# A change to a kernel

A Trainium2 kernel in raw Bass. Each change is traced through the code before it is run; then its result is given, and at the end why.

## The inputs

From the reference program:

~~~python
kernel_name = 'mk_gnn_ffn_d1_gnn_r64_172ed7'
~~~

The reference program's inputs, by name, type and shape:

~~~text
x: float32 [128, 768]
src: int32 [4096]
dst: int32 [4096]
L0_gnn_W1: float32 [768, 6144]
L0_gnn_a_src1: float32 [8, 768]
L0_gnn_a_dst1: float32 [8, 768]
L0_gnn_b1: float32 [6144]
L0_gnn_W2: float32 [6144, 768]
L0_gnn_a_src2: float32 [1, 768]
L0_gnn_a_dst2: float32 [1, 768]
L0_gnn_b2: float32 [768]
L0_ffn_Wg: float32 [768, 8]
L0_ffn_bg: float32 [8]
L0_ffn_W1: float32 [8, 768, 3072]
L0_ffn_b1: float32 [8, 3072]
L0_ffn_W2: float32 [8, 3072, 768]
L0_ffn_b2: float32 [8, 768]
L0_ffn_Wv: float32 [768]
L0_ffn_bv: float32 []
L0_ffn_Wm: float32 [768]
L0_ffn_bm: float32 []
L0_ffn_Wo: float32 [2, 768]
L0_ffn_bo: float32 [768]
L0_ffn_bk_scale: float32 []
~~~

## The kernel

This version passes the check below. Parts that the changes do not touch are left out, as marked.

~~~python
import concourse.bass as bass
from concourse import mybir
from contextlib import ExitStack
P = 128
N = 128
D = 768
HEADS = 8
EDGES = 4096
EXPERTS = 8
HID = 3072
KT = D // P
HB = D // 2
QU = HID // D
CAP = 64
ROUNDS = EXPERTS
SLOTS = 8
GRAINS = 4
POOL_GRAIN = 2
VECTOR_GRAINS = (0, 1, 3)
KEEP = 12
EPS = 1e-5
VMAX = 3.0
FCLAMP = 10.0
NEG = -1e30
FAR = 1e18
CL = 8
CH = N // CL
BACK = 32
CP = BACK + CH
CHUNK_SCALE = 2.3 ** -CL
GROUP = 4
SMALL = 10
GNN_HALVES = 2 * 2 * HEADS
ROUND_HALVES = 2 * 2 * QU
EARLY = 3
ATONCE = 6
WARM = (6, 4, 9, 13, 2, 9, 4, 6, 4, 4)
UNITS = [("up", 0), ("up", 1), ("down", 0), ("up", 2), ("down", 1), ("up", 3), ("down", 2), ("down", 3)]
def gnn_moe_kernel(nc, x, src, dst, gw1, gas1, gad1, gb1, gw2, gas2, gad2, gb2,
                   wg, bg, w1, b1, w2, b2, wv, bv, wm, bm, wo, bo, bks, out):
    f32, f32r, bf16, i32 = mybir.dt.float32, mybir.dt.float32r, mybir.dt.bfloat16, mybir.dt.int32
    ALU, ACT = mybir.AluOpType, mybir.ActivationFunctionType
    AX = mybir.AxisListType.X
    V, S, G, T = nc.vector, nc.scalar, nc.gpsimd, nc.tensor
    ctx = ExitStack()
    with ctx:
        ctx.enter_context(nc.allow_non_contiguous_dma(reason="the gate's columns, 768 words each"))
        def sem(name):
            return ctx.enter_context(nc.semaphore(name))
        base = (nc.sbuf_base + 31) // 32 * 32
        ctx.enter_context(nc.sbuf_tensor("slab", [P, (nc.sbuf_usable_end - base - 64) // 4], f32))
        top = [base]
        def size(shape, dt):
            n = 2 if dt == bf16 else 4
            for s in shape[1:]:
                n *= s
            return (n + 31) // 32 * 32
        def place(name, shape, dt=f32):
            t = nc.alloc_sbuf_tensor_at(name, shape, dt, offset=top[0])
            top[0] += size(shape, dt)
            return t
        def region(tenants):
            first, end, got = top[0], top[0], []
            for tensors in tenants:
                top[0] = first
                got += [place(*t) for t in tensors]
                end = max(end, top[0])
            top[0] = end
            return got
# ... lines 70 to 73 left out
        (src_hot, dst_hot, early_rows, eluT, gathered, upper, biased, active, hidden,
         y_sb, ffn, place_now, place_T) = region([
             [("src_hot", [P, 8, P], bf16), ("dst_hot", [P, 8, P], bf16), ("early_rows", [1, 3, 2, D])],
             [("eluT", [P, HEADS * KT, P])],
             [("gathered", [P, KT, P], f32r), ("upper", [P, 2, D]), ("biased", [P, KT, CAP]),
              ("active", [P, KT, CAP]), ("hidden", [P, 2, KT, P], f32r), ("y_sb", [P, D]),
              ("ffn", [P, D]), ("place_now", [P, P]), ("place_T", [P, P])]])
        (rows, cf_w, cf_v, cf_t, cf_m, cf_mm, cf_s, cf_x, cf_n, cf_p, cf_b, cf_y, cf_th, cf_q, cf_r, cf_a,
         cf_d, cf_c, cf_g, cf_e, cf_f) = region([
             [("rows", [1, 2, D])],
             [("cf_w", [CP, CL + 2, 4 * (CL + 2)]), ("cf_v", [CP, CL]), ("cf_t", [CP, 4 * (CL + 2)]),
# ... lines 85 to 88 left out
              ("cf_f", [P, CL, 2])]])
        att_rows, annex0, wo_rows, wv_rows = region([
            [("att_rows", [P, 2, 2, D])],
            [("annex0", [P, 3, D])],
            [("wo_rows", [P, 2, D]), ("wv_rows", [P, 2, D])]])
        att2_rows, gb2_rows, annex1 = region([
            [("att2_rows", [P, 2, D]), ("gb2_rows", [P, 2, D])],
            [("annex1", [P, 3, D])]])
        x_sb = place("x_sb", [P, D])
        x1 = place("x1", [P, D])
        xc = place("xc", [P, D])
        xn = place("xn", [P, D])
        xT = place("xT", [P, KT, P])
# ... lines 102 to 129 left out
        bv_c = place("bv_c", [P, 1])
        bk_c = place("bk_c", [P, 1])
        minus_bk = place("minus_bk", [P, 1])
        half_pow = place("half_pow", [P, 1])
        alpha = place("alpha", [P, 2, HEADS])
# ... lines 135 to 165 left out
        ps = ctx.enter_context(nc.psum_tensor("ps", [P, 8, 512], f32))
        def col(i, n=1):
            return small[:, i:i + n]
        SUM, MEAN, VAR, RSTD, MX, SS, RS = 0, 1, 2, 3, 4, 12, 20
        TOPP, VSUM, VSLOT, SCORE, VCOL, SMAX, IDX = 28, 29, 30, 31, 32, 33, 34
        raw_in = [sem(f"raw_in{i}") for i in range(SLOTS)]
        annex_in = [sem(f"annex_in{i}") for i in range(2)]
        used = sem("used")
        x_in, edges_in, small_in = sem("x_in"), sem("edges_in"), sem("small_in")
        early_in = sem("early_in")
        row_in = sem("row_in")
        spread = sem("spread")
        iota_done, pool_ones = sem("iota_done"), sem("pool_ones")
        dve_step = sem("dve_step")
        consts = sem("consts")
        var_ready, rstd_ready = sem("var_ready"), sem("rstd_ready")
        xc_ready, xT_done = sem("xc_ready"), sem("xT_done")
        xT_first, xT_second = sem("xT_first"), sem("xT_second")
        xn_ready, pre_split = sem("xn_ready"), sem("pre_split")
        hot_ready, hot_used = sem("hot_ready"), sem("hot_used")
        bias_done, bias_ready = sem("bias_done"), sem("bias_ready")
        h_ready = sem("h_ready")
        alpha_used = sem("alpha_used")
        att_scores, att_shift, att_exp = sem("att_scores"), sem("att_shift"), sem("att_exp")
        att_prob, att_turned, att_ready = sem("att_prob"), sem("att_turned"), sem("att_ready")
        agg_done, elu_in, elu_exp, elu_ready = sem("agg_done"), sem("elu_in"), sem("elu_exp"), sem("elu_ready")
        h2_ready, out2_done = sem("h2_ready"), sem("out2_done")
        logit_done, gate_in, gate_exp = sem("logit_done"), sem("gate_in"), sem("gate_exp")
        onehot_ready, rank_done, hot_T_ready = sem("onehot_ready"), sem("rank_done"), sem("hot_T_ready")
        b2_ready = sem("b2_ready")
        route_ready, score_exp = sem("route_ready"), sem("score_exp")
        score_ready, score_turned, thr_ready, thr_done = (sem("score_ready"), sem("score_turned"),
                                                          sem("thr_ready"), sem("thr_done"))
        hi_ready, lo_ready, lo_pool = sem("hi_ready"), sem("lo_ready"), sem("lo_pool")
        upper_ready = sem("upper_ready")
        turned, biased_ready, gelu_done, hidden_ready = (sem("turned"), sem("biased_ready"),
                                                         sem("gelu_done"), sem("hidden_ready"))
        y_ready, scattered, ffn_added = sem("y_ready"), sem("scattered"), sem("ffn_added")
        place_ready, place_turned, place_T_ready = (sem("place_ready"), sem("place_turned"),
                                                    sem("place_T_ready"))
        gather_done, gathered_ready = sem("gather_done"), sem("gathered_ready")
        minus_ready, wo_scaled = sem("minus_ready"), sem("wo_scaled")
        last_dot, last_placed, last_scaled, x1_done = sem("last_dot"), sem("last_placed"), sem("last_scaled"), sem("x1_done")
        v_ready, v_turned = sem("v_ready"), sem("v_turned")
        cf_init, cf_ready, cf_moved = sem("cf_init"), sem("cf_ready"), sem("cf_moved")
        final_ready, out_done = sem("final_ready"), sem("out_done")
        def used_in(r, pos):
            return GRAINS * (2 * HEADS + 2 * QU * r + pos)
        annex = [annex0, annex1]
        def in_annex(i, first):
            return first and SLOTS + 2 <= i < SLOTS + 4
        def ring_slot(i, first):
            return i % SLOTS if first and i < SLOTS + 2 else (i - 2) % SLOTS
        def half_unit(i, first):
            return annex[i - SLOTS - 2][:, :, :] if in_annex(i, first) else raw[:, ring_slot(i, first), :, :]
        def landing(i, first):
            return annex_in[i - SLOTS - 2] if in_annex(i, first) else raw_in[ring_slot(i, first)]
        def landed(r, i, first):
            if in_annex(i, first):
                return 16
            late = 0 if first and i < SLOTS + 2 else 2
            return 16 * (GNN_HALVES // SLOTS + 2 * r + (i - late) // SLOTS + 1)
        def blocks(t):
            return t.rearrange("p (b c) -> p b c", b=2)
        block = ctx.enter_context(nc.Block())
        @block.sync
        def _(sp):
            def gnn_half(n):
                unit, half = n // 2, n % 2
                if unit < HEADS:
                    rows_ = gw1[half * 3 * P:(half + 1) * 3 * P, unit * D:(unit + 1) * D]
                else:
                    at = (unit - HEADS) * D + half * 3 * P
                    rows_ = gw2[at:at + 3 * P, :]
                return rows_.rearrange("(k p) c -> p k c", p=P)
            sp.dma_start(x_sb[:, :], x).then_inc(x_in, 16)
            for n in range(GNN_HALVES):
                if n >= SLOTS:
                    sp.wait_ge(used, 2 * (n - SLOTS + 1))
                sp.dma_start(raw[:, n % SLOTS, :, :], gnn_half(n)).then_inc(raw_in[n % SLOTS], 16)
                if n == 0:
                    for j, vectors in enumerate((gas1, gad1)):
                        sp.dma_start(early_rows[0:1, :, j, :], vectors[0:EARLY, :].unsqueeze(0)).then_inc(early_in, 16)
            def load_round(r, e, first=False):
                for i in range(ROUND_HALVES):
                    kind, q = UNITS[i // 2]
                    half = i % 2
                    if kind == "up":
                        view = w1[e, half * 3 * P:(half + 1) * 3 * P, q * D:(q + 1) * D]
                    else:
                        view = w2[e, q * D + half * 3 * P:q * D + (half + 1) * 3 * P, :]
                    if in_annex(i, first):
                        sp.wait_ge(alpha_used, HEADS + (0 if half == 0 else 2))
                    elif first and i < SLOTS:
                        sp.wait_ge(used, 2 * (GNN_HALVES + i - SLOTS + 1))
                    else:
                        unit = 2 * QU * r + (i - (SLOTS + 2 if beside_annex(r, i) else SLOTS)) // 2
                        if half == 0:
                            sp.wait_ge(lo_ready, 3 * unit + 2)
                        elif isinstance(r, int):
                            sp.wait_ge(lo_ready, 3 * unit + 3)
                            sp.wait_ge(lo_pool, unit + 1)
                        else:
                            sp.wait_ge(used, used_in(0, unit + 1))
                    sp.dma_start(half_unit(i, first),
                                 view.rearrange("(k p) c -> p k c", p=P)).then_inc(landing(i, first), 16)
            def beside_annex(r, i):
                return isinstance(r, int) and SLOTS + 4 <= ROUND_HALVES * r + i < 2 * SLOTS + 4
            load_round(0, 0, first=True)
            load_round(1, 1)
            with sp.Fori(2, ROUNDS) as r:
                load_round(r, r)
            sp.wait_ge(route_ready, 1)
            rounds = sp.value_load(route[0:1, 0:1], min_val=ROUNDS, max_val=ROUNDS + 1)
            expert = sp.value_load(route[0:1, 1:2], min_val=0, max_val=EXPERTS - 1)
            with sp.If(rounds > ROUNDS):
                load_round(ROUNDS, expert)
            sp.end_ifs()
            sp.wait_ge(final_ready, 1)
            sp.dma_start(out, xc[:, :]).then_inc(out_done, 16)
            sp.wait_ge(out_done, 16)
        @block.gpsimd
        def _(pool):
            pairs = [(gas1[h:h + 1, :], gad1[h:h + 1, :]) for h in range(HEADS)]
            pairs += [(gas2, gad2), (gb2, gb2), (wo[0:1, :], wo[1:2, :]), (wv, bo)]
            targets = [att2_rows, gb2_rows, wo_rows, wv_rows]
            def split_last(r, pos):
                pool.wait_ge(hi_ready, GRAINS * (2 * QU * r + pos) + POOL_GRAIN + 1)
                G.tensor_tensor(wlo[:, POOL_GRAIN, :, :], half_unit(2 * pos + 1, isinstance(r, int))[:, :, 0:HB],
                                whi[:, POOL_GRAIN, :, :].bitcast(f32), ALU.subtract).then_inc(lo_pool, 1)
# ... lines 296 to 301 left out
            def fetch(i, landed):
                for j in range(2):
                    pool.dma_start(places[i][:, j, :], pairs[i][j]).then_inc(landed, 16)
            for i in range(EARLY, ATONCE):
                fetch(i, row_in)
            pool.wait_ge(var_ready, 1)
            pool.wait_ge(pool_ones, 1)
            G.tensor_tensor(col(RSTD), col(VAR), half_pow[:, :], ALU.pow).then_inc(rstd_ready, 1)
            pool.wait_ge(early_in, 32)
            def spread_pair(i):
                if i >= EARLY:
                    pool.wait_ge(row_in, 32 * (max(i, HEADS - 1 if i >= ATONCE else ATONCE - 1) - EARLY + 1))
                if 2 <= i < HEADS:
                    pool.wait_ge(alpha_used, i - 1)
                target = att_rows[:, i % 2, :, :] if i < HEADS else targets[i - HEADS][:, :, :]
                n = 1 if i == HEADS + 1 else 2
                G.partition_broadcast(target[:, 0:n, :].rearrange("p a c -> p (a c)"),
                                      places[i][:, 0:n, :].rearrange("p a c -> p (a c)")).then_inc(spread, 1)
                following = {EARLY: (ATONCE, ATONCE + 1), ATONCE: (HEADS,)}.get(i, (i + 1,) if i >= HEADS else ())
                for later_pair in following:
                    if later_pair < len(pairs):
                        pool.wait_ge(spread, i + 1)
                        fetch(later_pair, row_in)
            for i in range(HEADS + 2):
                spread_pair(i)
            split_last(0, 0)
            pool.wait_ge(var_ready, 2)
            G.tensor_tensor(col(RSTD), col(VAR), half_pow[:, :], ALU.pow).then_inc(rstd_ready, 1)
            def round_(r, first=0, end=2 * QU):
                for pos in range(first, end):
                    split_last(r, pos)
            round_(0, first=1, end=2 * QU - 1)
            pool.wait_ge(lo_ready, 3 * (2 * QU - 2))
            spread_pair(HEADS + 2)
            round_(0, first=2 * QU - 1)
            spread_pair(HEADS + 3)
            pool.wait_ge(spread, len(pairs))
            G.memset(cf_w[:, 0:2, :], 0.0).then_inc(cf_init, 1)
            G.memset(cf_s[:, 0, :], 0.0).then_inc(cf_init, 1)
            G.memset(cf_d[:, :, 1], -1.0)
            pool.wait_ge(cf_init, 2)
            for at in range(2):
                for row, sign in ((0, 1.0), (1, 1.0), (2, -1.0), (3, -1.0)):
                    first = 4 * row + 2 * at + row % 2
                    G.memset(cf_w[:, at, first::16], sign)
            G.memset(cf_s[:, 0, 0:1], 1.0 / FAR)
            G.memset(cf_s[:, 0, 2:3], 1.0).then_inc(cf_init, 1)
            pool.wait_ge(route_ready, 1)
            rounds = pool.value_load(route[0:1, 0:1], min_val=ROUNDS, max_val=ROUNDS + 1)
            with pool.Fori(1, rounds) as r:
                round_(r)
            pool.wait_ge(last_scaled, 1)
            G.tensor_tensor(x1[:, :], x1[:, :], ffn[:, :], ALU.add).then_inc(x1_done, 1)
        @block.scalar
        def _(act):
            act.dma_start(edges_i[:, 0, :], src.rearrange("(p j) -> p j", p=P)).then_inc(edges_in, 16)
            act.dma_start(edges_i[:, 1, :], dst.rearrange("(p j) -> p j", p=P)).then_inc(edges_in, 16)
            for target, view in (
                    (gb1_rows[:, :], gb1.rearrange("(j p) -> j p", p=P)),
                    (b1_rows[:, 0, :], b1[0:4, :].rearrange("e (j p) -> (e j) p", p=P)),
                    (b1_rows[:, 1, :], b1[4:8, :].rearrange("e (j p) -> (e j) p", p=P)),
                    (b2_sb[:, :], b2),
                    (gate_w[:, :, 0:EXPERTS], wg.rearrange("(k p) e -> p k e", p=P)),
                    (gate_w[:, :, EXPERTS:EXPERTS + 1], wm.rearrange("(k p) e -> p k e", p=P)),
                    (gate_b[:, 0:EXPERTS], bg.to_broadcast([P, EXPERTS])),
                    (gate_b[:, EXPERTS:EXPERTS + 1], bm.to_broadcast([P, 1])),
                    (bv_c[:, :], bv.to_broadcast([P, 1])),
                    (bk_c[:, :], bks.to_broadcast([P, 1]))):
                act.dma_start(target, view).then_inc(small_in, 16)
            def split_high(r, pos, j):
                i, b = 2 * pos + j // 2, j % 2
                first = isinstance(r, int)
                if b == 0:
                    act.wait_ge(landing(i, first), landed(r, i, first))
                S.copy(whi[:, j, :, :], half_unit(i, first)[:, :, b * HB:(b + 1) * HB]).then_inc(hi_ready, 1)
            def take_head(h):
                act.wait_ge(used, GRAINS * (h + 1))
                b = 2 * (h % 2)
                S.activation(blocks(h_sb[:, h, :]), ps[:, b:b + 2, 0:HB], ACT.Identity,
                             scale=col(RSTD)).then_inc(h_ready, 1)
            def exponents(a, n):
                act.wait_ge(att_shift, a + 1)
                S.activation(att_p[:, 0:n, :], att_e[:, 0:n, :], ACT.Exp).then_inc(att_exp, 1)
            def elu_exponent(k):
                act.wait_ge(elu_in, k + 1)
                S.activation(elu_e[:, k % 2, :, :], elu_e[:, k % 2, :, :], ACT.Exp).then_inc(elu_exp, 1)
            act.wait_ge(rstd_ready, 1)
            for h in range(4):
                take_head(h)
            act.wait_ge(bias_done, 1)
# ... lines 392 to 410 left out
            act.wait_ge(used, GRAINS * 2 * HEADS)
            S.copy(blocks(h2_sb[:, :]), ps[:, 0:2, 0:HB]).then_inc(h2_ready, 1)
            act.wait_ge(att_shift, 3)
            S.activation(att_p[:, 0, :], att_e[:, 0, :], ACT.Exp, bias=col(MX)).then_inc(att_exp, 1)
# ... lines 415 to 417 left out
            S.activation(prob[:, :], prob[:, :], ACT.Exp)
            S.activation(col(SCORE), logit[:, EXPERTS:EXPERTS + 1], ACT.Exp, scale=-1.0).then_inc(gate_exp, 1)
            S.preload_act_table(ACT.Gelu_apprx_tanh)
            act.wait_ge(rank_done, 1)
            act.wait_ge(place_ready, 1)
            S.copy(place_T[:, :], ps[:, 7, 128:256]).then_inc(hot_T_ready, 1)
            def round_(r, first=False):
                def split_highs(pos, grains):
                    for j in grains:
                        act.wait_ge(used, used_in(r, pos - 1) + j + 1)
                        split_high(r, pos, j)
                def take_upper(q):
                    act.wait_ge(used, used_in(r, UNITS.index(("up", q)) + 1))
                    b = 2 * (q % 2)
                    S.copy(blocks(upper[:, q % 2, :]), ps[:, b:b + 2, 0:HB]).then_inc(upper_ready, 1)
                def gelu(q):
                    act.wait_ge(biased_ready, QU * r + q + 1)
                    S.activation(active[:, :, :], biased[:, :, :], ACT.Gelu_apprx_tanh).then_inc(gelu_done, 1)
                for pos, (kind, q) in enumerate(UNITS):
                    if first and pos == 0:
                        continue
                    split_highs(pos, range(1))
                    if pos >= 2 and UNITS[pos - 2][0] == "up":
                        gelu(UNITS[pos - 2][1])
                    split_highs(pos, range(1, 3))
                    if pos == 0:
                        take_y(r)
                    elif UNITS[pos - 1][0] == "up":
                        take_upper(UNITS[pos - 1][1])
                    split_highs(pos, range(3, GRAINS))
                    if first and pos == 1:
                        act.wait_ge(b2_ready, 1)
                        S.copy(blocks(ffn[:, :]), ps[:, 6:8, 0:HB]).then_inc(ffn_added, 1)
                    if pos == 2:
                        act.wait_ge(place_turned, r + 1)
                        S.copy(place_T[:, :], ps[:, 5, HB:512]).then_inc(place_T_ready, 1)
            def take_y(n):
                act.wait_ge(used, used_in(n, 0))
                S.copy(blocks(y_sb[:, :]), ps[:, 6:8, 0:HB]).then_inc(y_ready, 1)
            round_(0, first=True)
            act.wait_ge(route_ready, 1)
            rounds = act.value_load(route[0:1, 0:1], min_val=ROUNDS, max_val=ROUNDS + 1)
            with act.Fori(1, rounds) as r:
                round_(r)
            act.wait_ge(last_dot, 1)
            take_y(rounds)
            act.wait_ge(scattered, rounds)
            S.activation(blocks(ffn[:, :]), ps[:, 4:6, 0:HB], ACT.Identity, scale=col(TOPP)).then_inc(last_scaled, 1)
            act.wait_ge(spread, HEADS + 3)
            act.wait_ge(minus_ready, 1)
            S.activation(wo_rows[:, 0, :], wo_rows[:, 0, :], ACT.Identity, scale=bk_c[:, :])
            S.activation(wo_rows[:, 1, :], wo_rows[:, 1, :], ACT.Identity, scale=minus_bk[:, :]).then_inc(wo_scaled, 1)
        @block.vector
        def _(dve):
            steps = [0]
            def step(ins):
                steps[0] += 1
                ins.then_inc(dve_step, 1)
                dve.wait_ge(dve_step, steps[0])
            dve.wait_ge(iota_done, 2)
            V.tensor_copy(free_f[:, :], free_i[:, :])
            V.memset(ones[:, :], 1.0)
            V.memset(rank[:, EXPERTS + 1:EXPERTS + 2], 0.0)
            V.memset(hot_wide[:, EXPERTS:P], 0.0)
            step(V.tensor_copy(part_f[:, :], part_i[:, :]))
            V.tensor_scalar(later[:, :], free_f[:, :], part_f[:, :], None, ALU.is_gt)
            V.tensor_scalar(ident_b[:, :], free_f[:, :], part_f[:, :], None, ALU.is_equal)
            V.tensor_scalar(e8[:, :], free_f[:, 0:EXPERTS], -float(EXPERTS), None, ALU.add)
            for copy in range(2):
                V.tensor_scalar(slot_no[:, copy, :], free_f[:, 0:CAP], 1.0, None, ALU.add)
            step(V.tensor_scalar(ident[:, :], free_f[:, :], part_f[:, :], None, ALU.is_equal))
            V.tensor_tensor(fold[:, :], ident[:, 0:CAP], ident[:, CAP:2 * CAP], ALU.add).then_inc(consts, 1)
            def normalise(source, i):
                step(V.tensor_scalar(col(MEAN), col(SUM), 1.0 / D, None, ALU.mult))
                V.tensor_scalar(xc[:, :], source[:, :], col(MEAN), None, ALU.subtract).then_inc(xc_ready, 1)
                dve.wait_ge(xc_ready, i)
                step(V.tensor_tensor_reduce(out=xn[:, :], in0=xc[:, :], in1=xc[:, :], scale=1.0, scalar=0.0,
                                            op0=ALU.mult, op1=ALU.add, accum_out=col(SS)))
                V.tensor_scalar(col(VAR), col(SS), 1.0 / D, EPS, ALU.mult, ALU.add).then_inc(var_ready, 1)
            def take_xT(i):
                dve.wait_ge(xT_done, 2 * i - 1)
                V.tensor_copy(xT[:, 0:3, :].rearrange("p k t -> p (k t)"), ps[:, 5, 0:HB]).then_inc(xT_first, 1)
                if i == 1:
                    dve.wait_ge(xT_done, 2)
                    V.tensor_copy(xT[:, 3:KT, :].rearrange("p k t -> p (k t)"), ps[:, 6, 0:HB]).then_inc(xT_first, 1)
            dve.wait_ge(x_in, 16)
            step(V.reduce_sum(col(SUM), x_sb[:, :], AX))
            normalise(x_sb, 1)
            take_xT(1)
            dve.wait_ge(edges_in, 32)
            step(V.tensor_copy(edges_f[:, :, :], edges_i[:, :, :]))
            def hot_edges(c):
                if c:
                    dve.wait_ge(hot_used, c)
                for j, target in ((0, src_hot), (1, dst_hot)):
                    last = V.tensor_tensor(target[:, :, :], free_f[:, :].unsqueeze(1).to_broadcast([P, 8, P]),
                                           edges_f[:, j, 8 * c:8 * c + 8].unsqueeze(2).to_broadcast([P, 8, P]),
                                           ALU.is_equal)
                last.then_inc(hot_ready, 1)
            def take_counts():
                dve.wait_ge(hot_used, 4)
                V.tensor_copy(counts[:, :], ps[:, 7, 0:P])
                step(V.tensor_scalar(mask_bias[:, :], ps[:, 7, 0:P], 0.0, NEG, ALU.is_equal, ALU.mult))
            def head_alpha(h):
                dve.wait_ge(h_ready, h + 1)
                dve.wait_ge(spread, h + 1)
                for j in range(2):
                    dot = V.tensor_tensor_reduce(out=xc[:, :], in0=h_sb[:, h, :], in1=att_rows[:, h % 2, j, :],
                                                 scale=1.0, scalar=0.0, op0=ALU.mult, op1=ALU.add,
                                                 accum_out=alpha[:, j, h:h + 1])
                    if j == 0:
                        step(dot)
                dot.then_inc(alpha_used, 1)
                dve.wait_ge(alpha_used, h + 1)
            def attention(a, n, dst_alpha, turned_at):
                R = ps[:, 4, 0:n * P].rearrange("p (h s) -> p h s", h=n)
# ... lines 534 to 548 left out
            def split_low(r, pos, j):
                i, b = 2 * pos + j // 2, j % 2
                dve.wait_ge(hi_ready, GRAINS * (2 * QU * r + pos) + j + 1)
                V.tensor_tensor(wlo[:, j, :, :], half_unit(i, isinstance(r, int))[:, :, b * HB:(b + 1) * HB],
                                whi[:, j, :, :].bitcast(f32), ALU.subtract).then_inc(lo_ready, 1)
            def elu(k):
                shape = [P, 3, P]
                y, e = elu_y[:, k % 2, :, :], elu_e[:, k % 2, :, :]
                dve.wait_ge(agg_done, k + 1)
                if k >= 2:
                    dve.wait_ge(elu_ready, k - 1)
                step(V.tensor_tensor(y, ps[:, 5 + k % 2, 0:HB].rearrange("p (j t) -> p j t", j=3),
                                     gb1_T[:, 3 * k:3 * k + 3].unsqueeze(2).to_broadcast(shape), ALU.add))
                V.tensor_scalar(e, y, 0.0, None, ALU.min).then_inc(elu_in, 1)
                step(V.tensor_scalar(y, y, 0.0, None, ALU.max))
                if k % 8:
                    elu_out(k - 1)
            def elu_out(k):
                dve.wait_ge(elu_exp, k + 1)
                V.scalar_tensor_tensor(out=eluT[:, 3 * k:3 * k + 3, :], in0=elu_e[:, k % 2, :, :], scalar=-1.0,
                                       in1=elu_y[:, k % 2, :, :], op0=ALU.add, op1=ALU.add).then_inc(elu_ready, 1)
# ... lines 570 to 608 left out
            elu_out(7)
            dve.wait_ge(spread, HEADS + 2)
            V.tensor_tensor(x1[:, :], x_sb[:, :], gb2_rows[:, 0, :], ALU.add)
            attention(1, GROUP, alpha[:, 1, GROUP:2 * GROUP], ps[:, 4, 0:512])
            for k in range(8, 16):
# ... lines 614 to 617 left out
            dve.wait_ge(h2_ready, 1)
            dve.wait_ge(spread, HEADS + 1)
            for j in range(2):
                dot = V.tensor_tensor_reduce(out=xc[:, :], in0=h2_sb[:, :],
                                             in1=att2_rows[:, j, :], scale=1.0, scalar=0.0,
                                             op0=ALU.mult, op1=ALU.add, accum_out=alpha2[:, j, :])
                if j == 0:
                    dot.then_inc(alpha_used, 1)
# ... lines 626 to 635 left out
            dve.wait_ge(att_exp, 3)
            V.tensor_tensor_reduce(out=p, in0=p, in1=counts[:, :], scale=1.0, scalar=0.0, op0=ALU.mult,
                                   op1=ALU.add, accum_out=col(SS)).then_inc(att_prob, 1)
            dve.wait_ge(att_prob, 3)
            V.reciprocal(col(RS), col(SS))
# ... lines 641 to 643 left out
            dve.wait_ge(att_ready, 3)
            step(V.scalar_tensor_tensor(out=blocks(x1[:, :]), in0=ps[:, 2:4, 0:HB], scalar=col(RS),
                                        in1=blocks(x1[:, :]), op0=ALU.mult, op1=ALU.add, accum_out=col(SUM)))
            normalise(x1, 2)
            take_xT(2)
            dve.wait_ge(rstd_ready, 2)
            V.tensor_scalar(xn[:, :], xc[:, :], col(RSTD), None, ALU.mult).then_inc(xn_ready, 1)
            dve.wait_ge(logit_done, 1)
            step(V.scalar_tensor_tensor(out=logit[:, :], in0=ps[:, 7, 0:EXPERTS + 1], scalar=col(RSTD),
# ... lines 653 to 666 left out
            V.reduce_sum(route_f[:, 0:1], over[:, :], AX)
            step(V.tensor_tensor_reduce(out=best8[:, :], in0=over[:, :], in1=free_f[:, 0:EXPERTS], scale=1.0,
                                        scalar=0.0, op0=ALU.mult, op1=ALU.add, accum_out=route_f[:, 1:2]))
            step(V.tensor_scalar(route_f[:, 0:1], route_f[:, 0:1], float(ROUNDS), None, ALU.add))
            V.tensor_copy(route[:, :], route_f[:, :]).then_inc(route_ready, 1)
# ... lines 672 to 674 left out
            V.reciprocal(col(SCORE), col(SCORE)).then_inc(score_ready, 1)
            V.reciprocal(col(TOPP), col(SS))
            def take_gathered(r_done, bank):
                dve.wait_ge(gather_done, r_done)
                view = ps[:, bank, 0:HB].rearrange("p (k j) -> p k j", k=KT)
                V.tensor_copy(gathered[:, :, 0:CAP], view).then_inc(gathered_ready, 1)
                dve.wait_ge(gathered_ready, 2 * r_done - 1)
                V.tensor_tensor(gathered[:, :, CAP:P], view, gathered[:, :, 0:CAP].bitcast(f32),
                                ALU.subtract).then_inc(gathered_ready, 1)
# ... lines 684 to 689 left out
            V.max(top16[:, 8:16], score_row[:, 1, :]).then_inc(thr_ready, 1)
            dve.wait_ge(small_in, 16 * SMALL)
            V.tensor_scalar(minus_bk[:, :], bk_c[:, :], -1.0, None, ALU.mult).then_inc(minus_ready, 1)
            step(V.tensor_tensor_reduce(out=best8[:, :], in0=over[:, :], in1=rank[:, 0:EXPERTS], scale=1.0,
                                        scalar=0.0, op0=ALU.mult, op1=ALU.add, accum_out=rank[:, 8:9]))
            step(V.tensor_scalar(rank[:, 8:9], rank[:, 8:9], -float(CAP), None, ALU.add))
            step(V.tensor_tensor(b1_over[:, :, :], b1_T[:, 0:EXPERTS, :],
                                 over[:, :].unsqueeze(2).to_broadcast([P, EXPERTS, QU * KT]), ALU.mult))
            step(V.reduce_sum(b1_T[:, EXPERTS, :], b1_over[:, :, :].rearrange("p e j -> p j e"), AX))
            def take_threshold():
                dve.wait_ge(thr_done, 1)
                step(V.tensor_scalar(keep[:, :], col(SCORE), ps[:, 5, HB:HB + 1], None, ALU.is_ge))
                V.tensor_scalar(own_step[:, :], step_mask[:, :], keep[:, :], None, ALU.mult)
            def add_ffn(n):
                dve.wait_ge(scattered, n)
                dve.wait_ge(ffn_added, n)
                V.tensor_tensor(blocks(ffn[:, :]), ps[:, 4:6, 0:HB], blocks(ffn[:, :]),
                                ALU.add).then_inc(ffn_added, 1)
            def round_(r, first=False):
                def add_bias(q):
                    dve.wait_ge(turned, QU * r + q + 1)
                    V.tensor_tensor(biased[:, :, :], ps[:, 4, 0:HB].rearrange("p (k j) -> p k j", k=KT),
                                    b1_T[:, bass.ds(r, 1), q * KT:(q + 1) * KT].rearrange("p o k -> p (o k)")
                                    .unsqueeze(2).to_broadcast([P, KT, CAP]),
                                    ALU.add).then_inc(biased_ready, 1)
                def split_hidden(q):
                    dve.wait_ge(gelu_done, QU * r + q + 1)
                    V.tensor_copy(hidden[:, q % 2, :, 0:CAP], active[:, :, :]).then_inc(hidden_ready, 1)
                    dve.wait_ge(hidden_ready, 2 * (QU * r + q) + 1)
                    V.tensor_tensor(hidden[:, q % 2, :, CAP:P], active[:, :, :],
                                    hidden[:, q % 2, :, 0:CAP].bitcast(f32), ALU.subtract).then_inc(hidden_ready, 1)
                g0, g1, g3 = VECTOR_GRAINS
                for pos in range(2 * QU):
                    if first and pos == 0:
                        continue
                    split_low(r, pos, g0)
                    if pos >= 2 and UNITS[pos - 2][0] == "up":
                        split_hidden(UNITS[pos - 2][1])
                    split_low(r, pos, g1)
                    split_low(r, pos, g3)
                    if pos == 0:
                        add_ffn(r)
                    if pos >= 1 and UNITS[pos - 1][0] == "up":
                        add_bias(UNITS[pos - 1][1])
                    if pos == 3:
                        dve.wait_ge(place_turned, r + 1)
                        V.tensor_scalar(place_now[:, :], slot_no[:, :, :].rearrange("p a j -> p (a j)"),
                                        rank[:, bass.ds(r + 1, 1)], None, ALU.is_equal).then_inc(place_ready, 1)
                    if pos == 2 * QU - 1:
                        take_gathered(r + 2, 5)
                    if first and pos == 2 * QU - 1:
                        take_threshold()
            round_(0, first=True)
            dve.wait_ge(route_ready, 1)
            rounds = dve.value_load(route[0:1, 0:1], min_val=ROUNDS, max_val=ROUNDS + 1)
            with dve.Fori(1, rounds) as r:
                round_(r)
            dve.wait_ge(spread, HEADS + 4)
            dve.wait_ge(ffn_added, rounds)
            V.tensor_tensor_reduce(out=xc[:, :], in0=ffn[:, :], in1=wv_rows[:, 0, :], scale=1.0, scalar=0.0,
                                   op0=ALU.mult, op1=ALU.add, accum_out=col(VSUM))
            dve.wait_ge(small_in, 16 * SMALL)
            step(V.scalar_tensor_tensor(out=x1[:, :], in0=wv_rows[:, 1, :], scalar=bk_c[:, :], in1=x1[:, :],
                                        op0=ALU.mult, op1=ALU.add))
            step(V.scalar_tensor_tensor(out=x1[:, :], in0=ffn[:, :], scalar=col(TOPP), in1=x1[:, :], op0=ALU.mult,
                                        op1=ALU.add))
            dve.wait_ge(used, used_in(rounds, 0))
            V.tensor_tensor_reduce(out=blocks(xc[:, :]), in0=ps[:, 6:8, 0:HB], in1=blocks(wv_rows[:, 0, :]), scale=1.0,
                                   scalar=0.0, op0=ALU.mult, op1=ALU.add, accum_out=col(VSLOT)).then_inc(last_dot, 1)
            dve.wait_ge(last_placed, 1)
            step(V.scalar_tensor_tensor(out=col(VCOL), in0=ps[:, 3, 0:1], scalar=col(VSUM), in1=col(TOPP), op0=ALU.add,
                                        op1=ALU.mult))
            step(V.tensor_scalar(col(VCOL), col(VCOL), bv_c[:, :], VMAX, ALU.add, ALU.min))
            V.scalar_tensor_tensor(out=v_steps[:, :], in0=col(VCOL).to_broadcast([P, CL]), scalar=-VMAX,
                                   in1=step_mask[:, :], op0=ALU.max, op1=ALU.mult).then_inc(v_ready, 1)
            dve.wait_ge(cf_init, 3)
            dve.wait_ge(v_turned, 1)
            step(V.tensor_copy(cf_v[:, :], ps[0:CP, 2, 0:CL]))
            V.tensor_copy(cf_d[:, :, 0], cf_v[0:CH, :])
            for i in range(CL):
                n = 4 * (CL + 1 - i)
                step(V.tensor_tensor(cf_t[:, 0:n], cf_w[:, i + 1, 4:4 + n], cf_w[:, i, 0:n], ALU.subtract))
                step(V.scalar_tensor_tensor(out=cf_w[:, i + 2, 0:n], in0=cf_w[:, i + 1, 0:n],
                                            scalar=cf_v[:, i:i + 1], in1=cf_t[:, 0:n], op0=ALU.mult, op1=ALU.add))
            V.tensor_tensor(cf_m[:, :, :].rearrange("p c (a b) -> p c a b", a=2),
                            cf_w[:, CL:CL + 2, 0:8].unsqueeze(1).to_broadcast([CP, CH, 2, 8]),
                            own_chunk[:, :].unsqueeze(2).unsqueeze(3).to_broadcast([CP, CH, 2, 8]),
                            ALU.mult).then_inc(cf_ready, 1)
            dve.wait_ge(cf_moved, 1)
            step(V.tensor_copy(cf_mm[:, :, :], ps[0:2, 7, 0:16 * CH].rearrange("p (c m) -> p c m", c=CH)))
            for c in range(CH - 1):
                step(V.tensor_tensor(cf_x[:, :, :], cf_mm[:, c, :].rearrange("p (a b) -> p a b", a=4),
                                     cf_s[:, c, :].unsqueeze(1).to_broadcast([2, 4, 4]), ALU.mult))
                step(V.reduce_sum(cf_s[:, c + 1, :], cf_x[:, :, :], AX))
            step(V.tensor_reduce(cf_n[:, :], cf_s[:, :, :], AX, ALU.max, apply_absolute_value=True))
            step(V.reciprocal(cf_n[:, :], cf_n[:, :]))
            V.tensor_tensor(cf_s[:, :, :], cf_s[:, :, :], cf_n[:, :].unsqueeze(2).to_broadcast([2, CH, 4]),
                            ALU.mult).then_inc(cf_ready, 1)
            dve.wait_ge(cf_moved, 2)
            step(V.tensor_tensor(cf_p[:, :, :], ps[0:CP, 7, 0:4 * CH].rearrange("p (c m) -> p c m", c=CH),
                                 own_chunk[:, :].unsqueeze(2).to_broadcast([CP, CH, 4]), ALU.mult))
            step(V.reduce_sum(cf_b[:, :], cf_p[:, :, :].rearrange("p c m -> p m c"), AX))
            step(V.tensor_tensor(cf_y[:, :, :, :], cf_w[:, 1:CL + 2, 0:8].rearrange("p s (a b) -> p s a b", a=2),
                                 cf_b[:, :].unsqueeze(1).unsqueeze(1).to_broadcast([CP, CL + 1, 2, 4]), ALU.mult))
            step(V.reduce_sum(cf_th[:, :, :], cf_y[:, :, :, :], AX))
            tx, ty = cf_th[:, 1:CL + 1, :], cf_th[:, 0:CL, :]
            V.tensor_tensor(cf_q[:, 0, :, :], ty, ty, ALU.mult)
            V.tensor_tensor(cf_q[:, 1, :, :], tx, ty, ALU.mult)
            step(V.tensor_tensor(cf_q[:, 2, :, :], tx[:, :, ::-1], ty, ALU.mult))
            V.reduce_sum(cf_r[:, :], cf_q[:, 0, :, :], AX)
            V.reduce_sum(cf_a[:, :, 0], cf_q[:, 1, :, :], AX)
            step(V.tensor_tensor(cf_a[:, :, 1], cf_q[:, 2, :, 0], cf_q[:, 2, :, 1], ALU.subtract))
            step(V.reciprocal(cf_r[:, :], cf_r[:, :]))
            V.tensor_tensor(cf_a[:, :, :], cf_a[:, :, :], cf_r[:, :].unsqueeze(2).to_broadcast([CP, CL, 2]),
                            ALU.mult).then_inc(cf_ready, 1)
            dve.wait_ge(cf_moved, 3)
            step(V.tensor_tensor(cf_c[:, :, :], ps[0:CH, 7, 0:2 * CL].rearrange("p (j c) -> p j c", j=CL),
                                 cf_d[:, :, :], ALU.subtract))
            step(V.tensor_tensor(cf_g[:, :, :], cf_c[:, :, :], cf_c[:, :, :], ALU.mult))
            step(V.reduce_sum(cf_e[:, :], cf_g[:, :, :], AX))
            step(V.reciprocal(cf_e[:, :], cf_e[:, :]))
            V.tensor_tensor(cf_g[:, :, :], cf_c[:, :, :], cf_e[:, :].unsqueeze(2).to_broadcast([CH, CL, 2]),
                            ALU.mult).then_inc(cf_ready, 1)
            dve.wait_ge(cf_moved, 4)
            step(V.tensor_tensor(cf_f[:, :, :], ps[:, 7, 0:2 * CL].rearrange("p (j c) -> p j c", j=CL),
                                 own_step[:, :].unsqueeze(2).to_broadcast([P, CL, 2]), ALU.mult))
            step(V.reduce_sum(feats[:, :], cf_f[:, :, :].rearrange("p j c -> p c j"), AX))
            step(V.tensor_scalar(feats[:, :], feats[:, :], FCLAMP, -FCLAMP, ALU.min, ALU.max))
            dve.wait_ge(x1_done, 1)
            dve.wait_ge(wo_scaled, 1)
            step(V.scalar_tensor_tensor(out=x1[:, :], in0=wo_rows[:, 0, :], scalar=feats[:, 0:1], in1=x1[:, :],
                                        op0=ALU.mult, op1=ALU.add))
            V.scalar_tensor_tensor(out=xc[:, :], in0=wo_rows[:, 1, :], scalar=feats[:, 1:2], in1=x1[:, :],
                                   op0=ALU.mult, op1=ALU.add).then_inc(final_ready, 1)
        @block.tensor
        def _(pe):
            def turn_x(i):
                pe.wait_ge(xc_ready, i)
                for half in range(2):
                    for k in range(3):
                        c = (3 * half + k) * P
                        last = T.transpose(ps[:, 5 + half, k * P:(k + 1) * P], xc[:, c:c + P], ident[:, :])
                    last.then_inc(xT_done, 1)
            def stay_warm(n, bank=7):
                for _ in range(n):
                    T.matmul(ps[:, bank, 0:P], ident[:, :], ident[:, :], start=True, stop=True)
            pe.wait_ge(consts, 1)
            stay_warm(WARM[0])
            turn_x(1)
            stay_warm(WARM[1])
            def raw_ready(n):
                pe.wait_ge(raw_in[n % SLOTS], 16 * (n // SLOTS + 1))
            def head_up(h, halves=(0, 1)):
                if h >= 2 and 0 in halves:
                    pe.wait_ge(h_ready, h - 1)
                for half in halves:
                    n = 2 * h + half
                    raw_ready(n)
                    if n == 1:
                        pe.wait_ge(xT_first, 2)
                    for k in range(3):
                        for b in range(2):
                            last = T.matmul(ps[:, 2 * (h % 2) + b, 0:HB], xT[:, 3 * half + k, :],
                                            raw[:, n % SLOTS, k, b * HB:(b + 1) * HB],
                                            start=(n % 2 == 0 and k == 0), stop=(n % 2 == 1 and k == 2))
                    last.then_inc(used, 2)
            def scores(a, n, source):
                if a:
                    pe.wait_ge(att_ready, a)
                for h in range(n):
                    last = T.matmul(ps[:, 4, h * P:(h + 1) * P], source(h).to_broadcast([P, P]), ident[:, :],
                                    start=True, stop=True)
                last.then_inc(att_scores, 1)
            def turn_weights(a, n, first):
                pe.wait_ge(att_prob, a + 1)
                for h in range(n):
                    last = T.transpose(ps[:, 4, first + h * P:first + (h + 1) * P], att_p[:, h, :], ident[:, :])
                last.then_inc(att_turned, 1)
            def aggregate(k):
                h = k // 2
                pe.wait_ge(att_ready, h // GROUP + 1)
                if k >= 2:
                    pe.wait_ge(elu_in, k - 1)
                for j in range(3):
                    c = (3 * (k % 2) + j) * P
                    last = T.matmul(ps[:, 5 + k % 2, j * P:(j + 1) * P], h_sb[:, h, c:c + P],
                                    att_T[:, h % GROUP, :], start=True, stop=True)
                last.then_inc(agg_done, 1)
            def head_down(h, halves=(0, 1)):
                for half in halves:
                    pe.wait_ge(elu_ready, 2 * h + half + 1)
                    n = 2 * (HEADS + h) + half
                    raw_ready(n)
                    for k in range(3):
                        for b in range(2):
                            last = T.matmul(ps[:, b, 0:HB], eluT[:, KT * h + 3 * half + k, :],
                                            raw[:, n % SLOTS, k, b * HB:(b + 1) * HB],
                                            start=(h == 0 and half == 0 and k == 0),
                                            stop=(h == HEADS - 1 and half == 1 and k == 2))
                    last.then_inc(used, 2)
            def turn_biases():
                pe.wait_ge(small_in, 16 * SMALL)
                T.transpose(ps[:, 4, 0:HEADS * KT], gb1_rows[:, :], ident[0:HEADS * KT, 0:HEADS * KT])
                for g in range(2):
                    last = T.transpose(ps[:, 4, 192 + 96 * g:288 + 96 * g], b1_rows[:, g, :], ident[0:96, 0:96])
                last.then_inc(bias_done, 1)
            def count_edges(c):
                pe.wait_ge(hot_ready, c + 1)
                for j in range(8):
                    last = T.matmul(ps[:, 7, 0:P], dst_hot[:, j, :], src_hot[:, j, :],
                                    start=(c == 0 and j == 0), stop=False)
                if c == 3:
                    last = T.matmul(ps[:, 7, 0:P], ident_b[:, :], ident_b[:, :], start=False, stop=True)
                last.then_inc(hot_used, 1)
# ... lines 904 to 979 left out
            def gather(bank):
                for k in range(KT):
                    last = T.matmul(ps[:, bank, k * CAP:(k + 1) * CAP], xn[:, k * P:(k + 1) * P],
                                    place_now[:, 0:CAP], start=True, stop=True)
                last.then_inc(gather_done, 1)
# ... lines 985 to 990 left out
            def first_ffn():
                pe.wait_ge(hot_T_ready, 1)
                for b in range(2):
                    last = T.matmul(ps[:, 6 + b, 0:HB], place_T[0:EXPERTS, :], b2_sb[:, b * HB:(b + 1) * HB],
                                    start=True, stop=True)
                last.then_inc(b2_ready, 1)
            def round_(r, first=False):
                unit0 = 2 * QU * r
                def stream(pos, stationary, bank, first, last_, grains=range(GRAINS)):
                    for j in grains:
# ... lines 1001 to 1005 left out
                        for k in range(3):
                            for part in (whi, wlo):
                                last = T.matmul(ps[:, bank + b, 0:HB], stationary[:, 3 * half + k, :],
                                                part[:, j, k, :],
                                                start=(first and half == 0 and k == 0 and part is whi),
                                                stop=(last_ and half == 1 and k == 2 and part is wlo))
                        last.then_inc(used, 1)
                def turn_upper(q):
                    pe.wait_ge(upper_ready, QU * r + q + 1)
                    for k in range(KT):
                        last = T.matmul(ps[:, 4, k * CAP:(k + 1) * CAP], upper[:, q % 2, k * P:(k + 1) * P],
                                        fold[:, :], start=True, stop=True)
                    last.then_inc(turned, 1)
                def up(q, grains):
                    stream(UNITS.index(("up", q)), gathered, 2 * (q % 2), True, True, grains)
                def down(q, grains):
                    if 0 in grains:
                        pe.wait_ge(hidden_ready, 2 * (QU * r + q + 1))
                    stream(UNITS.index(("down", q)), hidden[:, q % 2, :, :], 6, q == 0, q == QU - 1, grains)
# ... lines 1025 to 1035 left out
                else:
                    pe.wait_ge(ffn_added, r + 1)
                T.transpose(ps[:, 5, HB:512], place_now[:, :], ident[:, :]).then_inc(place_turned, 1)
                turn_upper(0)
                up(1, range(1, GRAINS))
                if first:
                    pe.wait_ge(ffn_added, 1)
                down(0, range(1))
                turn_upper(1)
# ... lines 1045 to 1061 left out
            def scatter(n):
                pe.wait_ge(y_ready, n)
                for b in range(2):
                    last = T.matmul(ps[:, 4 + b, 0:HB], place_T[:, :], y_sb[:, b * HB:(b + 1) * HB],
                                    start=True, stop=True)
                last.then_inc(scattered, 1)
            round_(0, first=True)
            pe.wait_ge(route_ready, 1)
            rounds = pe.value_load(route[0:1, 0:1], min_val=ROUNDS, max_val=ROUNDS + 1)
            with pe.Fori(1, rounds) as r:
                round_(r)
            pe.wait_ge(last_dot, 1)
            T.matmul(ps[:, 3, 0:1], place_T[:, :], col(VSLOT), start=True, stop=True).then_inc(last_placed, 1)
            pe.wait_ge(v_ready, 1)
            T.matmul(ps[0:CP, 2, 0:CL], to_forward[:, :], v_steps[:, :], start=True, stop=False)
            T.matmul(ps[0:CP, 2, 0:CL], to_back[:, :], v_steps[:, ::-1], start=False, stop=True).then_inc(v_turned, 1)
            pe.wait_ge(gathered_ready, 2 * rounds + 2)
            scatter(rounds)
            pe.wait_ge(cf_ready, 1)
            T.matmul(ps[0:2, 7, 0:16 * CH], direction[:, :], cf_m[:, :, :].rearrange("p c m -> p (c m)"),
# ... lines 1082 to 1093 left out
_SHAPES = {
# ... lines 1095 to 1102 left out
def kernel(**inputs):
# ... lines 1104 to 1109 left out
    for name, shape in _SHAPES.items():
        a = _np.ascontiguousarray(inputs[name]).reshape(shape)
        arrays[f"in_{name}"] = a
        args.append(nc.dram_tensor(f"in_{name}", shape, _mybir.dt.from_np(a.dtype), kind="ExternalInput").ap())
    out = nc.dram_tensor("out", (N, D), _mybir.dt.float32, kind="ExternalOutput").ap()
# ... lines 1115 to 1118 left out
~~~

## The check

Each version is built for the chip and then run in the instruction-level simulator with its race detector on. The run must end, and the outputs must be finite and agree with the reference within bounds. A version can fail by a data race, a semaphore race, a deadlock, NaN or inf, wrong values, a read of memory that it has not written, or a refusal by the build. The simulator fills memory that was never written with NaN and refuses most reads of bytes that still belong to an earlier tile.

## Change 1, to the kernel above

~~~diff
--- before.py
+++ after.py
@@ -204,8 +204,8 @@
         place_ready, place_turned, place_T_ready = (sem("place_ready"), sem("place_turned"),
                                                     sem("place_T_ready"))
         gather_done, gathered_ready = sem("gather_done"), sem("gathered_ready")
-        minus_ready, wo_scaled = sem("minus_ready"), sem("wo_scaled")
-        last_dot, last_placed, last_scaled, x1_done = sem("last_dot"), sem("last_placed"), sem("last_scaled"), sem("x1_done")
+        minus_ready, rows_scaled = sem("minus_ready"), sem("rows_scaled")
+        last_dot, last_placed, ffn_scaled, x1_done = sem("last_dot"), sem("last_placed"), sem("ffn_scaled"), sem("x1_done")
         v_ready, v_turned = sem("v_ready"), sem("v_turned")
         cf_init, cf_ready, cf_moved = sem("cf_init"), sem("cf_ready"), sem("cf_moved")
         final_ready, out_done = sem("final_ready"), sem("out_done")
@@ -350,8 +350,12 @@
             rounds = pool.value_load(route[0:1, 0:1], min_val=ROUNDS, max_val=ROUNDS + 1)
             with pool.Fori(1, rounds) as r:
                 round_(r)
-            pool.wait_ge(last_scaled, 1)
-            G.tensor_tensor(x1[:, :], x1[:, :], ffn[:, :], ALU.add).then_inc(x1_done, 1)
+            pool.wait_ge(rows_scaled, 1)
+            G.tensor_tensor(x1[:, :], x1[:, :], wv_rows[:, 1, :], ALU.add).then_inc(x1_done, 1)
+            for part, addend in enumerate((y_sb, ffn)):
+                pool.wait_ge(ffn_scaled, part + 1)
+                pool.wait_ge(x1_done, part + 1)
+                G.tensor_tensor(x1[:, :], x1[:, :], addend[:, :], ALU.add).then_inc(x1_done, 1)
         @block.scalar
         def _(act):
             act.dma_start(edges_i[:, 0, :], src.rearrange("(p j) -> p j", p=P)).then_inc(edges_in, 16)
@@ -459,14 +463,17 @@
             rounds = act.value_load(route[0:1, 0:1], min_val=ROUNDS, max_val=ROUNDS + 1)
             with act.Fori(1, rounds) as r:
                 round_(r)
+            act.wait_ge(spread, HEADS + 4)
+            act.wait_ge(minus_ready, 1)
+            S.activation(wo_rows[:, 0, :], wo_rows[:, 0, :], ACT.Identity, scale=bk_c[:, :])
+            S.activation(wo_rows[:, 1, :], wo_rows[:, 1, :], ACT.Identity, scale=minus_bk[:, :])
+            S.activation(wv_rows[:, 1, :], wv_rows[:, 1, :], ACT.Identity, scale=bk_c[:, :]).then_inc(rows_scaled, 1)
             act.wait_ge(last_dot, 1)
             take_y(rounds)
             act.wait_ge(scattered, rounds)
-            S.activation(blocks(ffn[:, :]), ps[:, 4:6, 0:HB], ACT.Identity, scale=col(TOPP)).then_inc(last_scaled, 1)
-            act.wait_ge(spread, HEADS + 3)
-            act.wait_ge(minus_ready, 1)
-            S.activation(wo_rows[:, 0, :], wo_rows[:, 0, :], ACT.Identity, scale=bk_c[:, :])
-            S.activation(wo_rows[:, 1, :], wo_rows[:, 1, :], ACT.Identity, scale=minus_bk[:, :]).then_inc(wo_scaled, 1)
+            S.activation(blocks(y_sb[:, :]), ps[:, 4:6, 0:HB], ACT.Identity, scale=col(TOPP)).then_inc(ffn_scaled, 1)
+            act.wait_ge(ffn_added, rounds)
+            S.activation(ffn[:, :], ffn[:, :], ACT.Identity, scale=col(TOPP)).then_inc(ffn_scaled, 1)
         @block.vector
         def _(dve):
             steps = [0]
@@ -746,13 +753,8 @@
                 round_(r)
             dve.wait_ge(spread, HEADS + 4)
             dve.wait_ge(ffn_added, rounds)
-            V.tensor_tensor_reduce(out=xc[:, :], in0=ffn[:, :], in1=wv_rows[:, 0, :], scale=1.0, scalar=0.0,
-                                   op0=ALU.mult, op1=ALU.add, accum_out=col(VSUM))
-            dve.wait_ge(small_in, 16 * SMALL)
-            step(V.scalar_tensor_tensor(out=x1[:, :], in0=wv_rows[:, 1, :], scalar=bk_c[:, :], in1=x1[:, :],
-                                        op0=ALU.mult, op1=ALU.add))
-            step(V.scalar_tensor_tensor(out=x1[:, :], in0=ffn[:, :], scalar=col(TOPP), in1=x1[:, :], op0=ALU.mult,
-                                        op1=ALU.add))
+            step(V.tensor_tensor_reduce(out=xc[:, :], in0=ffn[:, :], in1=wv_rows[:, 0, :], scale=1.0, scalar=0.0,
+                                        op0=ALU.mult, op1=ALU.add, accum_out=col(VSUM)))
             dve.wait_ge(used, used_in(rounds, 0))
             V.tensor_tensor_reduce(out=blocks(xc[:, :]), in0=ps[:, 6:8, 0:HB], in1=blocks(wv_rows[:, 0, :]), scale=1.0,
                                    scalar=0.0, op0=ALU.mult, op1=ALU.add, accum_out=col(VSLOT)).then_inc(last_dot, 1)
@@ -815,8 +817,7 @@
                                  own_step[:, :].unsqueeze(2).to_broadcast([P, CL, 2]), ALU.mult))
             step(V.reduce_sum(feats[:, :], cf_f[:, :, :].rearrange("p j c -> p c j"), AX))
             step(V.tensor_scalar(feats[:, :], feats[:, :], FCLAMP, -FCLAMP, ALU.min, ALU.max))
-            dve.wait_ge(x1_done, 1)
-            dve.wait_ge(wo_scaled, 1)
+            dve.wait_ge(x1_done, 3)
             step(V.scalar_tensor_tensor(out=x1[:, :], in0=wo_rows[:, 0, :], scalar=feats[:, 0:1], in1=x1[:, :],
                                         op0=ALU.mult, op1=ALU.add))
             V.scalar_tensor_tensor(out=xc[:, :], in0=wo_rows[:, 1, :], scalar=feats[:, 1:2], in1=x1[:, :],
~~~

### Trace

1. The diff, in order:
   - Semaphores: `wo_scaled` becomes `rows_scaled` and `last_scaled` becomes `ffn_scaled`. The count is unchanged.
   - Pool tail: one add into `x1` becomes three, of `wv_rows[:, 1, :]`, `y_sb` and `ffn`. It waits on `rows_scaled`, `ffn_scaled` and `x1_done`.
   - Scalar tail: the two `wo_rows` scalings move before the `last_dot` wait, and `wv_rows[:, 1, :]` is scaled as well. The wait on `spread` rises to HEADS + 4. The banks 4-5 result goes to `y_sb`, and `ffn` is scaled in place after a wait on `ffn_added`.
   - Vector tail: two updates of `x1` and a `small_in` wait go, and the VSUM dot gets a `step`.
   - Vector end: `x1_done` is awaited at 3, and `wo_scaled` is no longer awaited.

2. Arithmetic first. The old sum was x1 + bk·bo + TOPP·ffn + TOPP·scattered. The new terms are `wv_rows[:, 1, :]` scaled by `bk_c` (bo is the second half of pair `(wv, bo)`), `y_sb` = TOPP·banks 4-5, and `ffn` scaled by `col(TOPP)`. All four terms are there, each once. Only the order of the fp32 additions differs, which is rounding noise.

3. Can the early scalings read rows that are not yet written? Pairs number 8 + 4 = 12, and `spread_pair(HEADS + 3)` is index 11, whose broadcast makes `spread` 12. The Scalar engine waits `spread, HEADS + 4` = 12, so `wo_rows` and `wv_rows` are both written. That wait does not depend on the Scalar tail: pool issues pair 11 before its `pool.wait_ge(route_ready, 1)`. `bk_c` and `minus_bk` are covered by `minus_ready`, whose increment follows `dve.wait_ge(small_in, 16 * SMALL)`.

4. Does another tenant of that region still use those bytes? `annex0` holds unit 5's first half (i = 10) in [0, 3D), under `wo_rows` and half of `wv_rows`. Pool waits `lo_ready, 3 * (2 * QU - 2)` = 18 before pair 10, and the broadcasts themselves are unchanged. The scalings follow the broadcasts and touch only the same bytes. Rounds with a register `r` use `half_unit(i, False)`, which is always `raw`. No tenant comes back.

5. Does the Vector engine read a row while the Scalar engine rewrites it? The two dots read `wv_rows[:, 0, :]`. The Scalar engine writes only `wv_rows[:, 1, :]`. The old Vector read of row 1 is removed. `wo_rows` is read by Vector only after `x1_done` 3. The byte ranges are disjoint.

6. Pool's first add starts perhaps before `last_dot`. Is `x1` settled then? The last Vector write before the tail is `step(V.scalar_tensor_tensor(out=blocks(x1...)))`. Then `normalise(x1, 2)` reads it for `xc`, waits `xc_ready`, and increments `var_ready` on a later instruction. Pool executed `pool.wait_ge(var_ready, 2)` long before. In the printed Vector lines nothing touches `x1` between that point and the final pair. Lines 653 to 666 and 672 to 674 are left out, and nothing is assumed of them. The two updates that would have raced with pool are exactly those removed.

7. Pool against itself. The adds are chained through `x1`:
   - After `rows_scaled` 1: add, `x1_done` = 1.
   - part 0: waits `ffn_scaled` 1 and `x1_done` 1, adds `y_sb`, `x1_done` = 2.
   - part 1: waits `ffn_scaled` 2 and `x1_done` 2, adds `ffn`, `x1_done` = 3.

   Each Pool read after a Pool write has its own completion wait. The Trainium skill's page on the GPSIMD engine requires one where another core wrote the partitions; here every core even keeps its own. Vector's wait for 3 is met by exactly three increments, all from pool.

8. `y_sb` is reused as an output. Who still reads it? `take_y(rounds)` writes it and raises `y_ready` to rounds. `scatter(rounds)` waits for that and reads `y_sb` as the moving operand, and its last matmul raises `scattered`. In the loop, `take_y(r)` and `scatter(r)` for r = 1 to rounds-1 give rounds-1. The tail scatter gives rounds. With rounds = 8 the counts are 7, then 8. `act.wait_ge(scattered, rounds)` therefore closes the read before the overwrite. Both matmuls are covered, because the Trainium skill's TensorE page says matmuls complete in program order. The loop's scatter calls are partly in left-out lines, yet `add_ffn(n)` waiting `scattered, n` fits that count.

9. `ffn` scaled in place. Increments of `ffn_added`: one from the first Scalar copy, then one per `add_ffn(r)` for r = 1 to rounds-1, so rounds in all. With rounds = 9 the values run 1, 2, ..., 9. `act.wait_ge(ffn_added, rounds)` needs every add finished. Is the VSUM read of unscaled `ffn` finished? The dot is now inside `step`, which waits its completion, and `last_dot` is incremented only by the following dot. The Scalar engine waits `last_dot` before it reaches the scaling. So VSUM is taken from unscaled data. The final scatter is never added to `ffn`, as before.

10. The removed Vector waits. `small_in` was awaited already before `minus_bk`, so the later `bv_c` read keeps its cover. Removing `wo_scaled` leaves `wo_rows` to the chain Scalar third activation → `rows_scaled` → pool's first add → `x1_done` 3. Do the first two activations complete before the third's increment? The Scalar engine is strict FIFO per the TensorE page of the Trainium skill; that states queue order, and the old `wo_scaled` likewise sat only on the second. In addition, later waits and activations on that engine (`last_dot`, `take_y`, `ffn_scaled` 1 and 2) also precede `x1_done` 3. This leaves the `wo_rows` writes far behind by time and by order. The residual risk is only how the detector credits earlier instructions of one queue, and the prior form needed the same credit.

11. `xc` is written by the VSUM dot, then by the VSLOT dot. The `step` orders these two. The final `xc` write follows many steps. VSUM's consumer, the VCOL operation, is after the step. TOPP for the Scalar engine is written by `V.reciprocal` rounds before `last_dot`.

12. PSUM. The Scalar read of `ps[:, 4:6, 0:HB]` after `scattered` is the old access with a new destination. Banks 6-7: Vector's dot finishes (`last_dot`) before `take_y` reads them. Later PE writes to bank 7 follow the tail scatter, which waits for `y_ready`. The new SBUF-only scaling touches no bank.

13. Could anything cycle? Scalar tail waits: spread 12, minus_ready, last_dot, used, scattered, ffn_added. Vector reaches `last_dot` needing `spread`, `ffn_added` and `used`, none from the Scalar tail. PE needs `last_dot`, `v_ready`, `gathered_ready` 2·rounds + 2 (last `take_gathered` gives 2·(rounds+1)) and `y_ready`. Pool's tail needs Scalar only. Vector waits for pool at the end. The graph has no loop.

14. Operands. Pool adds f32 SBUF tiles of [128, 768], no PSUM. The activations use Identity with [P, 1] scales, as already used. `wo_scaled` and `last_scaled` have no printed use left. Lines 1082 to 1093 are left out and nothing is guessed of them.

15. Weighing: no printed line yields a fault. The riskiest new access is the overwrite of `y_sb` after PE's read, closed by `act.wait_ge(scattered, rounds)`; next is the early pool add into `x1`, closed by `pool.wait_ge(var_ready, 2)` and the removal of the Vector updates. The forecast is that this version passes.

Verdict before the run: it passes the check (chance of passing: 91 in 100).

### Result

The version passed the check.

## Why change 1 passed

A near version failed with a data race:

~~~text
RaceCondition: Single-core race (core 0)
WRITE(xc_96) without proper synchronization with prior op WRITE(xc_96) which is DVE instruction #541, but this WRITE is only synchronized with DVE instructions through #539.
Prior Instruction I-1936 : DVE TENSOR_TENSOR_REDUCE wait:S[ffn_added]>=R[DVE_tmp_load_route_142_1695] out=[dt.float32@xc_96_set:[[768, 128], [1, 768]], dt.float32@small_133_set+29:[[64, 128], [1, 1]]] in=[dt.float32@ffn_63_set:[[768, 128], [1, 768]], dt.float32@wv_rows_90_set:[[1536, 128], [1, 768]], 0, 1] isa_opcode=174 verify=True op_name=TENSOR_TENSOR_REDUCE rd1_en=True subdim=0 shape=CustomDveShape.TTSS imm2=0.0 row=1 perf_max=0 stateful=False 
[cut]
~~~

From that version to this one:

~~~diff
--- before.py
+++ after.py
@@ -754,6 +754,6 @@
             dve.wait_ge(spread, HEADS + 4)
             dve.wait_ge(ffn_added, rounds)
-            V.tensor_tensor_reduce(out=xc[:, :], in0=ffn[:, :], in1=wv_rows[:, 0, :], scale=1.0, scalar=0.0,
-                                   op0=ALU.mult, op1=ALU.add, accum_out=col(VSUM))
+            step(V.tensor_tensor_reduce(out=xc[:, :], in0=ffn[:, :], in1=wv_rows[:, 0, :], scale=1.0, scalar=0.0,
+                                        op0=ALU.mult, op1=ALU.add, accum_out=col(VSUM)))
             dve.wait_ge(used, used_in(rounds, 0))
             V.tensor_tensor_reduce(out=blocks(xc[:, :]), in0=ps[:, 6:8, 0:HB], in1=blocks(wv_rows[:, 0, :]), scale=1.0,
~~~

The easiest break was on the Vector queue, where two `tensor_tensor_reduce` calls write the same scratch tile, `xc`. In the kernel before the change, two `step(...)` updates of `x1` stood between the dot that fills `col(VSUM)` and the dot that fills `col(VSLOT)`. Each raised `dve_step` and waited for it, which put the first dot behind a completed later instruction. The change removes both. `dve.wait_ge(used, used_in(rounds, 0))` waits on PE work and says nothing of the first dot.

The near version left that dot bare. The message names a write of `xc_96` against the prior write by DVE instruction #541, a `TENSOR_TENSOR_REDUCE` reading `ffn_63` and `wv_rows_90`, with synchronisation only through #539. The printed part of the message does not show the second writer; in the code the next write of `xc` after that dot is the `VSLOT` dot. Wrapping the first dot in `step(...)` restores the wait, and that is the only difference.

The deciding rule comes from the message: program order on the Vector queue does not order two writes of the same bytes.

The step also finishes the read of unscaled `ffn` before `last_dot`, after which the Scalar engine scales `ffn` in place. On the other engines, `act.wait_ge(scattered, rounds)` guards the reuse of `y_sb`, and each Pool add after the first waits for the previous `x1_done`.

The trace in hindsight. The forecast was right. Step 11 decided it: `xc` is written by both dots and "The `step` orders these two"; the near version's message confirms this. Step 9 adds the second duty of that step, the read of `ffn` before its scaling. Step 10 rested on a guess that the third activation's increment also covers the two `wo_rows` activations before it; the pass settles that for the checker, not for the chip. Step 8 leaned on left-out scatter calls, and its tail count of 8 (or 9) is borne out by a run that ended. Step 15 ranked the risks otherwise than the near run: it named `y_sb` as riskiest, though the `xc` pair is what failed nearby.

To carry over. When instructions are removed from between two writers of one scratch tile on the Vector queue, check whether a removed one carried the completion wait that ordered them, even if the scratch value is never read.
